# Gated delta-rule attention and adapter feed-forward over 128 sequences of 32 tokens

A Trainium2 kernel in raw Bass, and a series of changes to it. Each change is traced through the code, then its result is given.

The kernel handles 4096 tokens in eight chunks of 512 and loops over sixteen key heads with two value heads each. For each head the tensor engine projects q and k into PSUM, the scalar and vector engines form the convolution and SiLU, and per-sequence products go through `rows` and DRAM to GpSimd, which solves a triangular system into `mix`. A second stage projects v and z, applies the mix from `mixbuf`, normalises, projects out and adds into `acc`, and a feed-forward part follows. The sync engine issues most of the loads and stores. The engines are ordered by explicit semaphores, and most awaited counts grow with the chunk index `w`, the unit index `u` or the head index.

## The inputs

The reference program's inputs, by name, type and shape:

~~~text
x: float32 [128, 32, 256]
itok_B_1_198: int32 [128]
itok_B_0_6: int32 [128]
L0_cond_weights: float32 [200, 32, 32]
L0_attn_W_qkv: float32 [8192, 256]
L0_attn_W_z: float32 [4096, 256]
L0_attn_W_b: float32 [32, 256]
L0_attn_W_a: float32 [32, 256]
L0_attn_conv_w: float32 [8192, 1, 4]
L0_attn_dt_bias: float32 [32]
L0_attn_A_log: float32 [32]
L0_attn_norm_w: float32 [128]
L0_attn_W_out: float32 [256, 4096]
L0_cond2_W: float32 [256, 256]
L0_cond2_A: float32 [8, 16, 256]
L0_cond2_Bm: float32 [8, 256, 16]
L0_cond2_scalings: float32 [8]
L0_ffn_W1: float32 [1024, 256]
L0_ffn_W2: float32 [256, 1024]
L0_ffn_W3: float32 [1024, 256]
~~~

## The kernel

This version passes the check below. Parts that the changes do not touch are left out, as marked.

~~~python
from contextlib import ExitStack
import numpy as np
import concourse.bass as bass
from concourse import mybir
F32 = mybir.dt.float32
F32R = mybir.dt.float32r
I32 = mybir.dt.int32
U32 = mybir.dt.uint32
ALU = mybir.AluOpType
ACT = mybir.ActivationFunctionType
P = 128
B, T, HID = 128, 32, 256
NTOK = B * T
QB = P // T
NQUAD = NTOK // P
CH = 512
NCH = NTOK // CH
QC = CH // P
BC = CH // T
KH = HID // P
NKH, NVH, HD, TAPS = 16, 32, 128, 4
NV = NVH // NKH
NSETS = 200
RW = 2 * T + 2
NAD, RANK = 8, 16
FF = 1024
FT = FF // P
NU = NV * NCH
def build_program(nc, x, itok_set, itok_ad, cond_w, w_qk, w_vz, w_o, w_ab, gate_col, norm_w,
                  lora_w, lora_a, lora_b, scal_col, ad_col, w1, w3, w2, had, ident_in, out):
    with ExitStack() as ctx:
        def sb(name, shape, dt=F32):
            return ctx.enter_context(nc.sbuf_tensor(name, shape, dt))
        def sem(name):
            return ctx.enter_context(nc.semaphore(name))
        gathered_d = nc.dram_tensor("gathered_d", [B, T * T], F32, kind="Internal").ap()
        prods_d = nc.dram_tensor("prods_d", [NKH, B, T, RW], F32, kind="Internal").ap()
        mix_d = nc.dram_tensor("mix_d", [NKH, B, NV, T, T], F32, kind="Internal").ap()
        gates_d = nc.dram_tensor("gates_d", [2 * NVH, NTOK], F32, kind="Internal").ap()
        cums_d = nc.dram_tensor("cums_d", [B, NVH, T], F32, kind="Internal").ap()
# ... lines 41 to 81 left out
        def bank(name, n=1):
            return ctx.enter_context(nc.psum_tensor(name, [P, 512 * n], F32))
        psA, psB, psT, psO, psR, psS = (bank(n) for n in ("psA", "psB", "psT", "psO", "psR", "psS"))
        psW = bank("psW", 2)
        psRv = psR[:, 0:QC * RW].rearrange("p (q c) -> p q c", c=RW)
        psWv = psW[:, :].rearrange("p (q o) -> p q o", o=HID)
        ld_x, ld_idx, ld_gath, st_gath, ld_cw, ld_const, ld_gates = map(sem, (
            "ld_x", "ld_idx", "ld_gath", "st_gath", "ld_cw", "ld_const", "ld_gates"))
        ld_xs = [sem("ld_xs_even"), sem("ld_xs_odd")]
        st_prods = [sem("st_prods_even"), sem("st_prods_odd")]
        zero_cw, cond_mm, cond_hi, cond_lo, gate_mm, gate_ev, wab_split = map(sem, (
            "zero_cw", "cond_mm", "cond_hi", "cond_lo", "gate_mm", "gate_ev", "wab_split"))
        g_act, g_dve, g_sum, st_gates, st_cums, consts_set, zero_mix = map(sem, (
            "g_act", "g_dve", "g_sum", "st_gates", "st_cums", "consts_set", "zero_mix"))
        ld_wqk, ld_wvz, ld_wo, wqk_used, wvz_used, wqk_ready, wvz_ready = map(sem, (
            "ld_wqk", "ld_wvz", "ld_wo", "wqk_used", "wvz_used", "wqk_ready", "wvz_ready"))
        q_mm, k_mm, q_tap, k_tap, q_conv, k_conv, q_ready, k_ready, qk_chain = map(sem, (
            "q_mm", "k_mm", "q_tap", "k_tap", "q_conv", "k_conv", "q_ready", "k_ready", "qk_chain"))
        q_sq, prod_mm, rows_ev, ld_prods = map(sem, ("q_sq", "prod_mm", "rows_ev", "ld_prods"))
        ld_gk, diff_ready, dec_ready, solve_chain, mix_ready, st_mix, ld_mix = map(sem, (
            "ld_gk", "diff_ready", "dec_ready", "solve_chain", "mix_ready", "st_mix", "ld_mix"))
        v_mm, z_mm, v_tap, v_chain, v_conv, v_ready, v_tr, v_tok, z_ready = map(sem, (
            "v_mm", "z_mm", "v_tap", "v_chain", "v_conv", "v_ready", "v_tr", "v_tok", "z_ready"))
        o_mm, y_ready, y_sq, out_mm, ms_ready, rstd_ready, acc_done = map(sem, (
            "o_mm", "y_ready", "y_sq", "out_mm", "ms_ready", "rstd_ready", "acc_done"))
        ld_ffn, had_mm, had_ev, had_add, x1_tr, x1_ev, xa_mm, xa_ev, h_mm, h_ev = map(sem, (
            "ld_ffn", "had_mm", "had_ev", "had_add", "x1_tr", "x1_ev", "xa_mm", "xa_ev", "h_mm", "h_ev"))
        up_mm, lin_mm, up_act, hid_ready, ff_mm, ff_add, st_out, msk = map(sem, (
            "up_mm", "lin_mm", "up_act", "hid_ready", "ff_mm", "ff_add", "st_out", "msk"))
        cw_blk = solve[:, 0:NQUAD * P].rearrange("p (q d) -> p q d", d=P)
# ... lines 112 to 130 left out
        hT = solve[:, 4096:5120].rearrange("p (k n) -> p k n", k=KH)
        xa_m = solve[:, 5120:5632]
        up_s = [vT, vtok]
        maskb = sqq[:, 0:B]
        adi = gateT[:, 0:B].bitcast(I32)
        outs = yT[:, :, :].rearrange("p b n -> p (b n)").rearrange("p (q o) -> p q o", o=HID)
        waits_stood = sem("waits_stood")
        def alone(eng):
            eng.sem_inc(waits_stood, 1)
        block = ctx.enter_context(nc.Block())
        @block.sync
        def _(sp):
            sp.dma_start(idx[:, 0:1], itok_set).then_inc(ld_idx, 16)
            for dst, src in ((ident[:, :], ident_in), (nw[:, :], norm_w),
                             (small[0:2 * NVH, 0:2], gate_col)):
                sp.dma_start(dst, src).then_inc(ld_const, 16)
            sp.dma_start(wab_in, w_ab).then_inc(ld_const, 16)
            sp.dma_start(wqk_in[:, :], w_qk[0]).then_inc(ld_wqk, 16)
            sp.wait_ge(ld_gath, 16)
            sp.dma_start(gathered_d, gath).then_inc(st_gath, 16)
            sp.wait_ge(st_gath, 16)
            sp.dma_start(cw, gathered_d.rearrange("(q b) (c d) -> (b c) q d", b=QB, d=T)).then_inc(ld_cw, 16)
            xq = x.rearrange("(g q b) c h -> g (b c) q h", q=QC, b=QB)
            for p in range(2):
                sp.dma_start(xs[:, p], xq[p]).then_inc(ld_xs[p], 16)
            for g in range(2, NCH):
                sp.wait_ge(cond_mm, g - 1)
                sp.dma_start(xs[:, g % 2], xq[g]).then_inc(ld_xs[g % 2], 16)
            sp.dma_start(acc[:, :, :], x.rearrange("(q b) c h -> (b c) q h", b=QB)).then_inc(ld_x, 16)
            sp.wait_ge(g_dve, 4)
            sp.dma_start(gates_d, graw).then_inc(st_gates, 16)
            sp.wait_ge(st_gates, 16)
            sp.dma_start(gsum[0], gates_d[0:NVH].rearrange("h (b t) -> b h t", t=T)).then_inc(ld_gates, 16)
            sp.wait_ge(g_sum, 5)
            sp.dma_start(cums_d, gsum[1]).then_inc(st_cums, 16)
            sp.wait_ge(st_cums, 16)
            beta_v = gates_d[NVH:2 * NVH].rearrange("(k v) (b t) -> k b v t", v=NV, t=T)
            cums_v = cums_d.rearrange("b (k v) t -> k b v t", v=NV)
            def gate_rows(kk):
                sp.dma_start(gk[:, 0], cums_v[kk]).then_inc(ld_gk, 16)
                sp.dma_start(gk[:, 1], beta_v[kk]).then_inc(ld_gk, 16)
            def products(kk, w0):
                for c in range(NCH):
                    sp.wait_ge(rows_ev, w0 + c + 1)
                    sp.dma_start(prods_d[kk].rearrange("(c q b) t w -> c (b t) q w", q=QC, b=QB)[c],
                                 rows[:, c % 2]).then_inc(st_prods[c % 2], 16)
                for p in range(2):
                    sp.wait_ge(st_prods[p], (w0 + NCH) * 8)
            def load_prods(kk):
                sp.dma_start(solve[:, 0:T * RW],
                             prods_d[kk].rearrange("b t w -> b (t w)")).then_inc(ld_prods, 16)
            def store_mix(kk):
                sp.wait_ge(mix_ready, kk + 1)
                sp.dma_start(mix_d[kk].rearrange("b v s t -> b (v s t)"),
                             solve[:, X0:X0 + NV * T * T]).then_inc(st_mix, 16)
            def load_mix(kk):
                sp.wait_ge(st_mix, (kk + 1) * 16)
                src = mix_d[kk].rearrange("(q b) v s t -> b v s q t", b=QB)
                for b in range(QB):
                    for v in range(NV):
                        sp.dma_start(mixT[32 * b:32 * b + 32, v, :, 32 * b:32 * b + 32],
                                     src[b, v]).then_inc(ld_mix, 16)
            gate_rows(0)
            products(0, 0)
# ... lines 195 to 198 left out
            sp.wait_ge(wqk_ready, 1)
            sp.dma_start(wqk_in[:, :], w_qk[1]).then_inc(ld_wqk, 16)
            store_mix(0)
            sp.wait_ge(zero_mix, 1)
            load_mix(0)
            with sp.Fori(0, NKH - 1) as i:
                sp.wait_ge(mix_ready, i + 1)
                gate_rows(i + 1)
                products(i + 1, (i + 1) * NCH)
                load_prods(i + 1)
                sp.wait_ge(wvz_ready, i + 1)
                sp.dma_start(wvz_in[:, :], w_vz[i + 1]).then_inc(ld_wvz, 16)
                sp.dma_start(wo_in[:, :], w_o[i + 1]).then_inc(ld_wo, 16)
                sp.wait_ge(wqk_ready, i + 2)
                sp.dma_start(wqk_in[:, :], w_qk[i + 2]).then_inc(ld_wqk, 16)
                store_mix(i + 1)
                sp.wait_ge(o_mm, (i + 1) * NU)
                alone(sp)
                load_mix(i + 1)
            sp.wait_ge(o_mm, NKH * NU)
            for dst, src in ((w2a, w2), (hads, had), (lws, lora_w), (las, lora_a), (lbs, lora_b),
                             (w1s, w1), (w3s, w3)):
                sp.dma_start(dst, src).then_inc(ld_ffn, 16)
            sp.wait_ge(z_ready, NKH * NU)
            sp.wait_ge(y_ready, NKH * NU)
            sp.dma_start(adi, itok_ad.partition_broadcast(P)).then_inc(ld_ffn, 16)
            sp.dma_start(small[:, 2:3], scal_col).then_inc(ld_ffn, 16)
            sp.dma_start(small[:, 3:4], ad_col).then_inc(ld_ffn, 16)
            outq = out.rearrange("(c q b) t h -> c (b t) q h", q=QC, b=QB)
            with sp.Fori(0, NCH) as c:
# ... lines 229 to 232 left out
        def _(pool):
            pool.wait_ge(ld_idx, 16)
            pool.indirect_dma_start(gath, None, cond_w,
                                    bass.IndirectOffsetOnAxis(ap=idx[:, 0:1].bitcast(U32), axis=0)).then_inc(ld_gath, 16)
            pool.memset(cw_blk, 0.0).then_inc(zero_cw, 1)
            pool.memset(ones[:, :], 1.0)
            pool.memset(half[:, :], -0.5)
            pool.memset(rows[:, :, :, :], 0.0).then_inc(consts_set, 1)
            def split(hi, lo, full, ready, n_hi):
                pool.tensor_copy(hi, full).then_inc(solve_chain, 1)
                pool.wait_ge(solve_chain, n_hi)
                pool.tensor_tensor(lo, full, hi.bitcast(F32), ALU.subtract).then_inc(ready, 1)
            wab_hi = wvz_hi[:, 0:KH, :]
            wab_lo = wvz_lo[:, 0:KH, :]
            pool.wait_ge(ld_const, 16 * 4)
            split(wab_hi, wab_lo, wab_in, wab_split, 1)
            STEPS = T - 1
            def qk_weights(n, ch):
                pool.wait_ge(ld_wqk, (n + 1) * 16)
                alone(pool)
                pool.tensor_copy(taps_qk[:, :, :], wqk_in[:, 4 * P:4 * P + 8].rearrange("p (a b) -> p a b", a=2))
                split(wqk_hi[:, :, :], wqk_lo[:, :, :],
                      wqk_in[:, 0:4 * P].rearrange("p (a b) -> p a b", a=4), wqk_ready, ch + 1)
            def vz_weights(n, ch):
                pool.wait_ge(ld_wvz, (n + 1) * 16)
                pool.wait_ge(ld_wo, (n + 1) * 16)
                alone(pool)
                pool.tensor_copy(taps_v[:, :, :], wvz_in[:, 8 * P:8 * P + 8].rearrange("p (a b) -> p a b", a=2))
                pool.tensor_scalar(wo[:, :, :], wo_in[:, :].rearrange("p (v o) -> p v o", v=NV),
                                   nw[:, 0:1], None, ALU.mult)
                split(wvz_hi[:, :, :], wvz_lo[:, :, :],
                      wvz_in[:, 0:8 * P].rearrange("p (a b) -> p a b", a=8), wvz_ready, ch + 1)
            qk_weights(0, 1)
            pool.wait_ge(ld_gates, 16)
            for n, sh in enumerate((1, 2, 4, 8, 16)):
                a, b = gsum[n % 2], gsum[(n + 1) % 2]
# ... lines 269 to 274 left out
            pool.memset(mixbuf[:, :], 0.0).then_inc(zero_mix, 1)
            def differences(kk):
                pool.wait_ge(ld_gk, (kk + 1) * 32)
                for v in range(NV):
                    g = gk[:, 0, v, :]
                    pool.tensor_tensor(dec[:, v], g.unsqueeze(1).broadcast_to([P, T, T]),
                                       g.unsqueeze(2).broadcast_to([P, T, T]), ALU.subtract).then_inc(solve_chain, 1)
            def clamp(kk, base):
                pool.wait_ge(solve_chain, base + 2)
                alone(pool)
                pool.tensor_scalar(dec[:, :, :, :], dec[:, :, :, :], 0.0, None, ALU.min).then_inc(diff_ready, 1)
            def solve_parts(kk, base):
                done = [base]
                def link(ins):
                    ins.then_inc(solve_chain, 1)
                    done[0] += 1
                def after():
                    pool.wait_ge(solve_chain, done[0])
                def norms():
                    pool.wait_ge(ld_prods, (kk + 1) * 16)
                    alone(pool)
                    flat = solve[:, 0:T * RW]
                    diag = flat[:, 0:(T - 1) * (RW + 1) + 1:RW + 1]
                    pool.tensor_scalar(inv_norm[:, 0, :], diag, 1e-24, None, ALU.max)
                    link(pool.tensor_scalar(inv_norm[:, 1, :], prods[:, :, 2 * T], 1e-24, None, ALU.max))
                    after()
                    iv = inv_norm[:, :, :].rearrange("p a t -> p (a t)")
                    link(pool.tensor_tensor(iv, iv, half[:, :], ALU.pow))
                    after()
                    link(pool.tensor_tensor(prods[:, :, 0:2 * T], prods[:, :, 0:2 * T],
                                            inv_norm[:, 0, :].unsqueeze(2).broadcast_to([P, T, 2 * T]), ALU.mult))
                def scale():
                    after()
                    row = inv_norm[:, :, :].rearrange("p a t -> p (a t)")
                    link(pool.tensor_tensor(prods[:, :, 0:2 * T], prods[:, :, 0:2 * T],
                                            row.unsqueeze(1).broadcast_to([P, T, 2 * T]), ALU.mult))
                    after()
                    alone(pool)
                    link(pool.affine_select(out=prods[:, :, T:2 * T], in_=prods[:, :, T:2 * T], compare_op=ALU.is_ge,
                                            fill=0.0, base=0, pattern=[[-1, T], [1, T]], channel_multiplier=0))
                def decays():
                    after()
                    pool.wait_ge(dec_ready, kk + 1)
                    if_first_store(kk)
                    link(pool.tensor_tensor(mix[:, :, :, :], dec[:, :, :, :],
                                            prods[:, :, T:2 * T].unsqueeze(1).broadcast_to([P, NV, T, T]), ALU.mult))
                    after()
                    link(pool.tensor_tensor(dec[:, :, :, :], dec[:, :, :, :],
                                            prods[:, :, 0:T].unsqueeze(1).broadcast_to([P, NV, T, T]), ALU.mult))
                    after()
                    link(pool.tensor_tensor(dec[:, :, :, :], dec[:, :, :, :],
                                            gk[:, 1].unsqueeze(2).broadcast_to([P, NV, T, T]), ALU.mult))
                def step(r):
                    n = T - r
                    tmp = step_tmp[:, 0:NV * r * n].rearrange("p (v s t) -> p v s t", v=NV, s=r)
                    after()
                    link(pool.tensor_tensor(tmp, dec[:, :, 0:r, r].unsqueeze(3).broadcast_to([P, NV, r, n]),
                                            mix[:, :, r, r:T].unsqueeze(2).broadcast_to([P, NV, r, n]), ALU.mult))
                    after()
                    link(pool.tensor_tensor(mix[:, :, 0:r, r:T], mix[:, :, 0:r, r:T], tmp, ALU.subtract))
                def last():
                    after()
                    pool.tensor_tensor(mix[:, :, :, :], mix[:, :, :, :],
                                       gk[:, 1].unsqueeze(3).broadcast_to([P, NV, T, T]),
                                       ALU.mult).then_inc(mix_ready, 1)
                def if_first_store(kk_):
                    if not isinstance(kk_, int):
                        pool.wait_ge(st_mix, kk_ * 16)
                return [norms, scale, decays] + [lambda r=r: step(r) for r in range(T - 1, 0, -1)] + [last]
            N_PARTS = 3 + 2 + 3 + 2 * STEPS
            def rstd_of(u, par):
                pool.wait_ge(ms_ready, u + 1)
                pool.tensor_tensor(rstd[:, par, :], ms[:, par, :], half[:, 0:QC], ALU.pow).then_inc(rstd_ready, 1)
            base = 2
            differences(0)
# ... lines 350 to 352 left out
            base = base + 2 + N_PARTS
            pool.wait_ge(prod_mm, NCH)
            pool.wait_ge(k_conv, NCH)
            qk_weights(1, base)
            base += 1
            EACH = 1 + 2 + N_PARTS + 1
            with pool.Fori(0, NKH - 1) as i:
# ... lines 360 to 365 left out
                for j in range(NU):
                    rstd_of(i * NU + j, j % 2)
                    for part in parts[len(parts) * j // NU:len(parts) * (j + 1) // NU]:
                        part()
                pool.wait_ge(prod_mm, (i + 2) * NCH)
                pool.wait_ge(k_conv, (i + 2) * NCH)
                qk_weights(i + 2, b0 + 3 + N_PARTS)
# ... lines 373 to 377 left out
        def _(pe):
            def three(ps, hi, lo, k0, cols):
                n = 0
                for k in range(KH):
                    for w, m in ((hi, xhi), (lo, xhi), (hi, xlo)):
                        mm = pe.matmul(ps, w[:, k0 + k, :], m[:, k, cols], start=(n == 0), stop=(n == 3 * KH - 1))
                        n += 1
                return mm
            pe.wait_ge(zero_cw, 2)
            for g in range(NCH):
                pe.wait_ge(ld_xs[g % 2], 16 * (g // 2 + 1))
                if g:
                    pe.wait_ge(cond_hi, g)
                    pe.wait_ge(cond_lo, g)
                for k in range(KH):
                    for q in range(QC):
                        mm = pe.matmul((psA, psB)[k][:, q * P:(q + 1) * P], xs[:, g % 2, q, k * P:(k + 1) * P],
                                       cw_blk[:, g * QC + q, :], start=True, stop=True)
                mm.then_inc(cond_mm, 1)
# ... lines 397 to 405 left out
            def q_proj(w, c):
                pe.wait_ge(q_conv, w + 0) if not isinstance(w, int) or w > 0 else None
                three(psA[:, :], wqk_hi, wqk_lo, 0, bass.ds(c, CH)).then_inc(q_mm, 1)
            def k_proj(w, c):
                pe.wait_ge(k_conv, w + 0) if not isinstance(w, int) or w > 0 else None
                three(psB[:, :], wqk_hi, wqk_lo, KH, bass.ds(c, CH)).then_inc(k_mm, 1)
            def prods_of(w, par, first):
                pe.wait_ge(q_ready, w + 1)
                pe.wait_ge(k_ready, w + 1)
                if not first:
                    pe.wait_ge(rows_ev, w)
                for q in range(QC):
                    for b in range(QB):
                        t0 = q * P + b * T
                        pe.matmul(psRv[b * T:(b + 1) * T, q, 0:2 * T], qkT[:, par, 0, t0:t0 + T],
                                  qkT[:, par, :, t0:t0 + T], start=True, stop=True)
                pe.wait_ge(q_sq, w + 1)
                for q in range(QC):
                    mm = pe.matmul(psRv[:, q, 2 * T:2 * T + 1], sqq[:, q * P:(q + 1) * P], ones[:, 0:1],
                                   start=True, stop=True)
                mm.then_inc(prod_mm, 1)
            def stage1(w0, first):
                if first:
                    q_proj(0, 0)
                    k_proj(0, 0)
                else:
                    q_proj(w0, 0)
                    k_proj(w0, 0)
                with pe.Fori(0, NCH // 2 - 1) as c2:
                    for p in range(2):
                        w = c2 * 2 + (w0 + p)
                        q_proj(w + 1, c2 * (2 * CH) + (p + 1) * CH)
                        k_proj(w + 1, c2 * (2 * CH) + (p + 1) * CH)
                        prods_of(w, p, False)
                q_proj(w0 + (NCH - 1), (NCH - 1) * CH)
                k_proj(w0 + (NCH - 1), (NCH - 1) * CH)
                prods_of(w0 + (NCH - 2), 0, False)
                prods_of(w0 + (NCH - 1), 1, False)
            def v_proj(u, v, c):
                pe.wait_ge(v_conv, u)
                three(psA[:, :], wvz_hi, wvz_lo, 4 * v, bass.ds(c, CH)).then_inc(v_mm, 1)
            def z_proj(u, v, c):
                pe.wait_ge(z_ready, u)
                three(psB[:, :], wvz_hi, wvz_lo, 4 * v + 2, bass.ds(c, CH)).then_inc(z_mm, 1)
            def turn_v(u):
                pe.wait_ge(v_ready, u + 1)
                pe.wait_ge(v_tok, u)
                for q in range(QC):
                    mm = pe.transpose(psT[:, q * P:(q + 1) * P], vT[:, q * P:(q + 1) * P], ident[:, :])
                mm.then_inc(v_tr, 1)
            def apply_mix(u, v, c):
                pe.wait_ge(v_tok, u + 1)
                pe.wait_ge(y_ready, u)
                for q in range(QC):
                    mm = pe.matmul(psO[:, q * P:(q + 1) * P], vtok[:, q * P:(q + 1) * P],
                                   mixbuf[:, bass.ds(v * (NQUAD * P) + c + q * P, P)], start=True, stop=True)
                mm.then_inc(o_mm, 1)
            def out_proj(u, v, par):
                pe.wait_ge(y_sq, u + 1)
                pe.wait_ge(acc_done, u)
                for q in range(QC):
                    pe.matmul(psS[:, q:q + 1], ysq[:, q * P:(q + 1) * P], ones[:, 0:1], start=True, stop=True)
                for q in range(QC):
                    mm = pe.matmul(psWv[:, q, :], yT[:, par, q * P:(q + 1) * P], wo[:, v, :], start=True, stop=True)
                mm.then_inc(out_mm, 1)
            def stage2(i):
                u0 = i * NU
                pe.wait_ge(wvz_ready, i + 1)
                pe.wait_ge(ld_mix, (i + 1) * (16 * QB * NV))
                v_proj(u0, 0, 0)
                def slot(u, c, k, head, last):
                    if not last:
                        v_proj(u + 1, (k + 1) % 2, c + (CH if k % 2 else 0))
                    turn_v(u)
                    z_proj(u, k % 2, c)
                    apply_mix(u, k % 2, c)
                    if not head:
                        out_proj(u - 1, (k + 1) % 2, (k + 1) % 2)
                slot(u0, 0, 0, True, False)
                slot(u0 + 1, 0, 1, False, False)
                with pe.Fori(1, NCH - 1) as c:
                    for k in range(2):
                        slot(u0 + c * 2 + k, c * CH, k, False, False)
                slot(u0 + (NU - 2), (NCH - 1) * CH, 0, False, False)
                slot(u0 + (NU - 1), (NCH - 1) * CH, 1, False, True)
                out_proj(u0 + (NU - 1), 1, 1)
# ... lines 492 to 504 left out
            for c in range(NCH):
                n0 = c * CH
                pe.wait_ge(acc_done, NKH * NU)
                if c:
                    pe.wait_ge(h_mm, c)
# ... lines 510 to 550 left out
        def _(act):
# ... lines 552 to 555 left out
            act.sem_inc(gate_ev, 2) if False else None
            act.wait_ge(ld_cw, 16)
            for g in range(NCH):
                if g == 0:
                    act.activation(small[0:1, 6:7], small[0:1, 0:1], ACT.Copy).then_inc(gate_ev, 1)
                act.wait_ge(gate_mm, g + 1) if g else None
                ps = (psT, psO)[g % 2]
                if g == 0:
                    act.activation(small[0:1, 5:6], small[0:1, 0:1], ACT.Copy).then_inc(gate_ev, 1)
                    act.wait_ge(gate_mm, 1)
                act.activation(graw[:, g * CH:(g + 1) * CH], ps[0:2 * NVH, :], ACT.Copy).then_inc(gate_ev, 1)
# ... lines 567 to 569 left out
            act.activation(b_rows, b_rows, ACT.Sigmoid).then_inc(g_act, 1)
            act.activation(small[0:NVH, 4:5], small[0:NVH, 1:2], ACT.Exp).then_inc(g_act, 1)
            act.wait_ge(g_dve, 1)
            act.activation(gtmp[0:NVH], gtmp[0:NVH], ACT.Exp, scale=-1.0).then_inc(g_act, 1)
            act.wait_ge(g_act, 3)
            act.activation(gtmp[0:NVH], gtmp[0:NVH], ACT.Ln, bias=1.0).then_inc(g_act, 1)
            def silu_qk(w, par, first):
                for a, ps, mm, tap in ((0, psA, q_mm, q_tap), (1, psB, k_mm, k_tap)):
                    act.wait_ge(mm, w + 1)
                    if not first:
                        act.wait_ge((q_ready, k_ready)[a], w)
                    act.activation(conv[:, a, :], ps[:, :], ACT.Copy, scale=taps_qk[:, a, TAPS - 1:TAPS]).then_inc(tap, 1)
                for a, cv, rd in ((0, q_conv, q_ready), (1, k_conv, k_ready)):
                    act.wait_ge(cv, w + 1)
                    act.activation(qkT[:, par, 1 - a, :], conv[:, a, :], ACT.Silu).then_inc(rd, 1)
                act.wait_ge(q_ready, w + 1)
                if not first:
                    act.wait_ge(prod_mm, w)
                act.activation(sqq[:, :], qkT[:, par, 1, :], ACT.Square).then_inc(q_sq, 1)
            def rows_out(w, par, first):
                act.wait_ge(prod_mm, w + 1)
                if not first:
                    act.wait_ge(st_prods[par], (w - par) * 8)
                act.activation(rows[:, par, :, 0:2 * T + 1], psRv[:, :, 0:2 * T + 1], ACT.Copy).then_inc(rows_ev, 1)
            def stage1(w0, first):
                silu_qk(w0, 0, first)
                silu_qk(w0 + 1, 1, False)
                rows_out(w0, 0, first)
                with act.Fori(1, NCH // 2) as c2:
                    for p in range(2):
                        w = c2 * 2 + (w0 + p)
                        silu_qk(w, p, False)
                        rows_out(w - 1, 1 - p, False)
                rows_out(w0 + (NCH - 1), 1, False)
            def tap_v(u, v):
                act.wait_ge(v_mm, u + 1)
                act.wait_ge(v_ready, u)
                act.activation(conv[:, 0, :], psA[:, :], ACT.Copy, scale=taps_v[:, v, TAPS - 1:TAPS]).then_inc(v_tap, 1)
            def silu_v(u):
                act.wait_ge(v_conv, u + 1)
                act.wait_ge(v_tr, u)
                act.activation(vT[:, :], conv[:, 0, :], ACT.Silu).then_inc(v_ready, 1)
            def stage2(i):
                u0 = i * NU
                act.wait_ge(wvz_ready, i + 1)
                tap_v(u0, 0)
                silu_v(u0)
                def slot(u, k, last):
                    act.wait_ge(v_tr, u + 1)
                    act.wait_ge(o_mm, u)
                    act.activation(vtok[:, :], psT[:, :], ACT.Copy).then_inc(v_tok, 1)
                    if not last:
                        tap_v(u + 1, 1 - k)
                    act.wait_ge(z_mm, u + 1)
                    act.wait_ge(y_ready, u)
                    act.activation(gateT[:, :], psB[:, :], ACT.Silu).then_inc(z_ready, 1)
                    if not last:
                        silu_v(u + 1)
                    act.wait_ge(y_ready, u + 1)
                    act.wait_ge(out_mm, u)
                    act.activation(ysq[:, :], yT[:, k, :], ACT.Square).then_inc(y_sq, 1)
                with act.Fori(0, NCH - 1) as c:
                    for k in range(2):
                        slot(u0 + c * 2 + k, k, False)
                slot(u0 + (NU - 2), 0, False)
                slot(u0 + (NU - 1), 1, True)
            def decay_exp(kk):
                act.wait_ge(diff_ready, kk + 1)
                act.activation(dec[:, :, :, :], dec[:, :, :, :], ACT.Exp).then_inc(dec_ready, 1)
            act.wait_ge(wqk_ready, 1)
            act.wait_ge(consts_set, 1)
            stage1(0, True)
            decay_exp(0)
# ... lines 643 to 660 left out
        def _(dve):
            dve.wait_ge(zero_cw, 1)
            dve.wait_ge(ld_cw, 16)
            for b in range(QB):
                last = dve.tensor_copy(cw_blk[32 * b:32 * b + 32, :, 32 * b:32 * b + 32], cw[32 * b:32 * b + 32, :, :])
# ... lines 666 to 672 left out
            a_rows = graw[0:NVH]
            dve.wait_ge(ld_const, 16 * 4)
            dve.wait_ge(gate_ev, NCH + 2)
            dve.tensor_scalar(a_rows, a_rows, small[0:NVH, 0:1], None, ALU.add).then_inc(v_chain, 1)
            dve.wait_ge(v_chain, 1)
            dve.scalar_tensor_tensor(gtmp[0:NVH], a_rows, -1.0, a_rows, ALU.mult, ALU.max).then_inc(g_dve, 1)
            dve.wait_ge(g_act, 4)
            dve.scalar_tensor_tensor(a_rows, a_rows, 0.0, gtmp[0:NVH], ALU.max, ALU.add).then_inc(g_dve, 1)
            dve.wait_ge(g_dve, 2)
            dve.tensor_scalar(a_rows, a_rows, small[0:NVH, 4:5], -1.0, ALU.mult, ALU.mult).then_inc(g_dve, 1)
            dve.wait_ge(g_dve, 3)
            dve.tensor_copy(small[0:1, 6:7], ones[0:1, 0:1]).then_inc(g_dve, 1)
            def tap(dst, ps, w, j):
                d = dst.rearrange("p (b t) -> p b t", t=T)[:, :, j:T]
                s = ps[:, :].rearrange("p (b t) -> p b t", t=T)[:, :, 0:T - j]
                return dve.scalar_tensor_tensor(d, s, w[:, TAPS - 1 - j:TAPS - j], d, ALU.mult, ALU.add)
            def conv_qk(w):
                dve.wait_ge(q_tap, w + 1)
                tap(conv[:, 0, :], psA, taps_qk[:, 0, :], 1).then_inc(qk_chain, 1)
                dve.wait_ge(k_tap, w + 1)
                tap(conv[:, 1, :], psB, taps_qk[:, 1, :], 1).then_inc(qk_chain, 1)
                for n in range(2):
                    for a, ps in ((0, psA), (1, psB)):
                        dve.wait_ge(qk_chain, w * 4 + (2 * n + a + 1 if n == 0 else 3 + a))
                        ins = tap(conv[:, a, :], ps, taps_qk[:, a, :], 2 + n)
                        ins.then_inc(qk_chain if n == 0 else (q_conv, k_conv)[a], 1)
            def stage1(w0):
                with dve.Fori(0, NCH) as c:
                    conv_qk(c + w0)
            def conv_v(u, v):
                dve.wait_ge(v_tap, u + 1)
                for j in (1, 2, 3):
                    if j > 1:
                        dve.wait_ge(v_chain, u * 2 + j)
                    ins = tap(conv[:, 0, :], psA, taps_v[:, v, :], j)
                    ins.then_inc(v_chain if j < 3 else v_conv, 1)
            def gate_y(u, par, head):
                dve.wait_ge(o_mm, u + 1)
                dve.wait_ge(z_ready, u + 1)
                if not head:
                    dve.wait_ge(out_mm, u - 1)
                dve.tensor_tensor(yT[:, par, :], psO[:, :], gateT[:, :], ALU.mult).then_inc(y_ready, 1)
            def add_out(u, par, quad):
                dve.wait_ge(out_mm, u + 1)
                dve.tensor_scalar(ms[:, par, :], psS[:, 0:QC], 1.0 / HD, 1e-6, ALU.mult, ALU.add).then_inc(ms_ready, 1)
                dve.wait_ge(rstd_ready, u + 1)
                for q in range(QC):
                    a = acc[:, bass.ds(quad + q, 1), :].rearrange("p q o -> p (q o)")
                    last = dve.scalar_tensor_tensor(a, psWv[:, q, :], rstd[:, par, q:q + 1], a, ALU.mult, ALU.add)
                last.then_inc(acc_done, 1)
            def stage2(i):
                u0 = i * NU
                dve.wait_ge(wvz_ready, i + 1)
                conv_v(u0, 0)
                def slot(u, k, quad, head, last):
                    if not last:
                        conv_v(u + 1, 1 - k)
                    gate_y(u, k, head)
                    if not head:
                        add_out(u - 1, 1 - k, quad)
                slot(u0, 0, 0, True, False)
                slot(u0 + 1, 1, 0, False, False)
                with dve.Fori(1, NCH - 1) as c:
                    slot(u0 + c * 2, 0, c * QC - QC, False, False)
                    slot(u0 + c * 2 + 1, 1, c * QC, False, False)
                slot(u0 + (NU - 2), 0, (NCH - 2) * QC, False, False)
                slot(u0 + (NU - 1), 1, (NCH - 1) * QC, False, True)
                add_out(u0 + (NU - 1), 1, (NCH - 1) * QC)
            dve.wait_ge(ld_x, 16)
            dve.wait_ge(wqk_ready, 1)
            stage1(0)
            with dve.Fori(0, NKH - 1) as i:
                dve.wait_ge(wqk_ready, i + 2)
                alone(dve)
                stage1(i * NCH + NCH)
                stage2(i)
            stage2(NKH - 1)
            def lin(j, a):
                return a[:, j, :]
            for j in range(FT):
# ... lines 753 to 766 left out
            dve.wait_ge(ld_ffn, 16 * 10)
            dve.wait_ge(q_sq, NKH * NCH)
            dve.tensor_copy(ysq[:, 0:B], adi).then_inc(msk, 1)
            dve.wait_ge(msk, 1)
            dve.tensor_scalar(maskb, ysq[:, 0:B], small[:, 3:4], small[:, 2:3], ALU.is_equal, ALU.mult).then_inc(msk, 1)
            dve.wait_ge(msk, 2)
            for c in range(NCH):
# ... lines 774 to 792 left out
                dve.tensor_tensor(outs, psWv[:, :, :], acc[:, c * QC:(c + 1) * QC, :], ALU.add).then_inc(ff_add, 1)
def vz_gate(pool, i, out_mm, v_conv, nu, gate_mm):
    if isinstance(i, int) and i == 0:
        return
    pool.wait_ge(gate_mm, NCH)
    pool.wait_ge(out_mm, i * nu)
    pool.wait_ge(v_conv, i * nu)
def kernel(x, itok_B_1_198, itok_B_0_6, L0_cond_weights, L0_attn_W_qkv, L0_attn_W_z, L0_attn_W_b, L0_attn_W_a,
           L0_attn_conv_w, L0_attn_dt_bias, L0_attn_A_log, L0_attn_norm_w, L0_attn_W_out, L0_cond2_W, L0_cond2_A,
# ... lines 802 to 805 left out
    def tiles(w):
        return np.asarray(w).reshape(-1, HD, KH, P).transpose(0, 3, 2, 1)
# ... lines 808 to 846 left out
    for name, a in ins.items():
        a = c(a)
        arrays[f"in_{name}"] = a
        args.append(nc.dram_tensor(f"in_{name}", a.shape, mybir.dt.from_np(a.dtype), kind="ExternalInput").ap())
    args.append(nc.dram_tensor("out_0", (B, T, HID), F32, kind="ExternalOutput").ap())
# ... lines 852 to 855 left out
~~~

## The check

Each version is built for the chip and then run in the instruction-level simulator with its race detector on. The run must end, and the outputs must be finite and agree with the reference within bounds. A version can fail by a data race (a PSUM bank conflict among them), a semaphore race, a deadlock, NaN or inf, wrong values, a read of memory that it has not written, or a refusal by the build. The simulator fills memory that was never written with NaN and refuses most reads of bytes that still belong to an earlier tile.

## Change 1, to the kernel above

This one passes the check and is taken as given; some later changes start from it.

~~~diff
--- before.py
+++ after.py
@@ -98,8 +98,8 @@
         q_mm, k_mm, q_tap, k_tap, q_conv, k_conv, q_ready, k_ready, qk_chain = map(sem, (
             "q_mm", "k_mm", "q_tap", "k_tap", "q_conv", "k_conv", "q_ready", "k_ready", "qk_chain"))
         q_sq, prod_mm, rows_ev, ld_prods = map(sem, ("q_sq", "prod_mm", "rows_ev", "ld_prods"))
-        ld_gk, diff_ready, dec_ready, solve_chain, mix_ready, st_mix, ld_mix = map(sem, (
-            "ld_gk", "diff_ready", "dec_ready", "solve_chain", "mix_ready", "st_mix", "ld_mix"))
+        ld_gk, gk_free, diff_ready, dec_ready, solve_chain, mix_ready, st_mix, ld_mix = map(sem, (
+            "ld_gk", "gk_free", "diff_ready", "dec_ready", "solve_chain", "mix_ready", "st_mix", "ld_mix"))
         v_mm, z_mm, v_tap, v_chain, v_conv, v_ready, v_tr, v_tok, z_ready = map(sem, (
             "v_mm", "z_mm", "v_tap", "v_chain", "v_conv", "v_ready", "v_tr", "v_tok", "z_ready"))
         o_mm, y_ready, y_sq, out_mm, ms_ready, rstd_ready, acc_done = map(sem, (
~~~

## Change 2, on top of change 1

~~~diff
--- before.py
+++ after.py
@@ -134,9 +134,6 @@
         maskb = sqq[:, 0:B]
         adi = gateT[:, 0:B].bitcast(I32)
         outs = yT[:, :, :].rearrange("p b n -> p (b n)").rearrange("p (q o) -> p q o", o=HID)
-        waits_stood = sem("waits_stood")
-        def alone(eng):
-            eng.sem_inc(waits_stood, 1)
         block = ctx.enter_context(nc.Block())
         @block.sync
         def _(sp):
@@ -202,7 +199,7 @@
             sp.wait_ge(zero_mix, 1)
             load_mix(0)
             with sp.Fori(0, NKH - 1) as i:
-                sp.wait_ge(mix_ready, i + 1)
+                sp.wait_ge(gk_free, i + 1)
                 gate_rows(i + 1)
                 products(i + 1, (i + 1) * NCH)
                 load_prods(i + 1)
@@ -213,7 +210,6 @@
                 sp.dma_start(wqk_in[:, :], w_qk[i + 2]).then_inc(ld_wqk, 16)
                 store_mix(i + 1)
                 sp.wait_ge(o_mm, (i + 1) * NU)
-                alone(sp)
                 load_mix(i + 1)
             sp.wait_ge(o_mm, NKH * NU)
             for dst, src in ((w2a, w2), (hads, had), (lws, lora_w), (las, lora_a), (lbs, lora_b),
@@ -247,16 +243,16 @@
             pool.wait_ge(ld_const, 16 * 4)
             split(wab_hi, wab_lo, wab_in, wab_split, 1)
             STEPS = T - 1
+            PER = 2 + 1 + 1 + 1 + 1 + 2 + 1 + 1 + 1 + 1 + 2 * STEPS
+            PRE = 4
             def qk_weights(n, ch):
                 pool.wait_ge(ld_wqk, (n + 1) * 16)
-                alone(pool)
                 pool.tensor_copy(taps_qk[:, :, :], wqk_in[:, 4 * P:4 * P + 8].rearrange("p (a b) -> p a b", a=2))
                 split(wqk_hi[:, :, :], wqk_lo[:, :, :],
                       wqk_in[:, 0:4 * P].rearrange("p (a b) -> p a b", a=4), wqk_ready, ch + 1)
             def vz_weights(n, ch):
                 pool.wait_ge(ld_wvz, (n + 1) * 16)
                 pool.wait_ge(ld_wo, (n + 1) * 16)
-                alone(pool)
                 pool.tensor_copy(taps_v[:, :, :], wvz_in[:, 8 * P:8 * P + 8].rearrange("p (a b) -> p a b", a=2))
                 pool.tensor_scalar(wo[:, :, :], wo_in[:, :].rearrange("p (v o) -> p v o", v=NV),
                                    nw[:, 0:1], None, ALU.mult)
@@ -281,7 +277,6 @@
                                        g.unsqueeze(2).broadcast_to([P, T, T]), ALU.subtract).then_inc(solve_chain, 1)
             def clamp(kk, base):
                 pool.wait_ge(solve_chain, base + 2)
-                alone(pool)
                 pool.tensor_scalar(dec[:, :, :, :], dec[:, :, :, :], 0.0, None, ALU.min).then_inc(diff_ready, 1)
             def solve_parts(kk, base):
                 done = [base]
@@ -292,7 +287,6 @@
                     pool.wait_ge(solve_chain, done[0])
                 def norms():
                     pool.wait_ge(ld_prods, (kk + 1) * 16)
-                    alone(pool)
                     flat = solve[:, 0:T * RW]
                     diag = flat[:, 0:(T - 1) * (RW + 1) + 1:RW + 1]
                     pool.tensor_scalar(inv_norm[:, 0, :], diag, 1e-24, None, ALU.max)
@@ -309,7 +303,6 @@
                     link(pool.tensor_tensor(prods[:, :, 0:2 * T], prods[:, :, 0:2 * T],
                                             row.unsqueeze(1).broadcast_to([P, T, 2 * T]), ALU.mult))
                     after()
-                    alone(pool)
                     link(pool.affine_select(out=prods[:, :, T:2 * T], in_=prods[:, :, T:2 * T], compare_op=ALU.is_ge,
                                             fill=0.0, base=0, pattern=[[-1, T], [1, T]], channel_multiplier=0))
                 def decays():
@@ -337,6 +330,8 @@
                     pool.tensor_tensor(mix[:, :, :, :], mix[:, :, :, :],
                                        gk[:, 1].unsqueeze(3).broadcast_to([P, NV, T, T]),
                                        ALU.mult).then_inc(mix_ready, 1)
+                    pool.wait_ge(mix_ready, kk + 1)
+                    pool.tensor_copy(small[:, 7:8], ones[:, 0:1]).then_inc(gk_free, 1)
                 def if_first_store(kk_):
                     if not isinstance(kk_, int):
                         pool.wait_ge(st_mix, kk_ * 16)
@@ -417,7 +412,7 @@
                 for q in range(QC):
                     for b in range(QB):
                         t0 = q * P + b * T
-                        pe.matmul(psRv[b * T:(b + 1) * T, q, 0:2 * T], qkT[:, par, 0, t0:t0 + T],
+                        pe.matmul(psRv[b * T:(b + 1) * T, q, 0:2 * T], qkT[:, par, 1, t0:t0 + T],
                                   qkT[:, par, :, t0:t0 + T], start=True, stop=True)
                 pe.wait_ge(q_sq, w + 1)
                 for q in range(QC):
@@ -743,7 +738,6 @@
             stage1(0)
             with dve.Fori(0, NKH - 1) as i:
                 dve.wait_ge(wqk_ready, i + 2)
-                alone(dve)
                 stage1(i * NCH + NCH)
                 stage2(i)
             stage2(NKH - 1)
~~~

The change removes `alone`, makes the sync loop wait on a `gk_free` that `last` increments through a copy into `small[:, 7:8]`, and takes the stationary operand in `prods_of` from `qkT[:, par, 1]`. Two things are to be checked: whether `gk_free` reaches `i + 1` only after the last read of `gk`, and whether `psRv` receives the products that `norms` and `decays` expect.

`last` reads `gk[:, 1]` in the multiply that increments `mix_ready`, and the copy that increments `gk_free` stands behind `pool.wait_ge(mix_ready, kk + 1)`. The reads in `differences` and `decays` increment `solve_chain`, which `clamp` and the next `after()` await. So `gk_free` at `i + 1` lies behind every read of `gk` for head `i`, and this place holds.

`silu_qk` writes `qkT[:, par, 1 - a, :]` with `a` 0 for q and 1 for k, so index 0 holds k and index 1 holds q. The moving operand gives k in columns 0:32 and q in 32:64. With q stationary, element (s, s) is q·k, yet `norms` reads it as `diag`, the squared norm of k.

A negative q·k is raised to 1e-24 by `ALU.max`, and the power -0.5 turns that into 1e12. Row and column scaling then put factors of up to 1e24 into `dec` and 1e12 into `mix`. One `step` multiplies these to about 1e36, and another factor of 1e24 passes fp32's 3.4e38. `tmp`, a view of `step_tmp`, becomes infinite.

Verdict: it produces NaN or inf.

Result: the version produced NaN or inf.

~~~text
NonfiniteError: step_tmp has 1046 nonfinite elements, 6.809895833333333%
~~~

## Change 3, on top of change 1

~~~diff
--- before.py
+++ after.py
@@ -134,9 +134,6 @@
         maskb = sqq[:, 0:B]
         adi = gateT[:, 0:B].bitcast(I32)
         outs = yT[:, :, :].rearrange("p b n -> p (b n)").rearrange("p (q o) -> p q o", o=HID)
-        waits_stood = sem("waits_stood")
-        def alone(eng):
-            eng.sem_inc(waits_stood, 1)
         block = ctx.enter_context(nc.Block())
         @block.sync
         def _(sp):
@@ -202,7 +199,7 @@
             sp.wait_ge(zero_mix, 1)
             load_mix(0)
             with sp.Fori(0, NKH - 1) as i:
-                sp.wait_ge(mix_ready, i + 1)
+                sp.wait_ge(gk_free, i + 1)
                 gate_rows(i + 1)
                 products(i + 1, (i + 1) * NCH)
                 load_prods(i + 1)
@@ -213,7 +210,6 @@
                 sp.dma_start(wqk_in[:, :], w_qk[i + 2]).then_inc(ld_wqk, 16)
                 store_mix(i + 1)
                 sp.wait_ge(o_mm, (i + 1) * NU)
-                alone(sp)
                 load_mix(i + 1)
             sp.wait_ge(o_mm, NKH * NU)
             for dst, src in ((w2a, w2), (hads, had), (lws, lora_w), (las, lora_a), (lbs, lora_b),
@@ -247,16 +243,16 @@
             pool.wait_ge(ld_const, 16 * 4)
             split(wab_hi, wab_lo, wab_in, wab_split, 1)
             STEPS = T - 1
+            PER = 2 + 1 + 1 + 1 + 1 + 2 + 1 + 1 + 1 + 1 + 2 * STEPS
+            PRE = 4
             def qk_weights(n, ch):
                 pool.wait_ge(ld_wqk, (n + 1) * 16)
-                alone(pool)
                 pool.tensor_copy(taps_qk[:, :, :], wqk_in[:, 4 * P:4 * P + 8].rearrange("p (a b) -> p a b", a=2))
                 split(wqk_hi[:, :, :], wqk_lo[:, :, :],
                       wqk_in[:, 0:4 * P].rearrange("p (a b) -> p a b", a=4), wqk_ready, ch + 1)
             def vz_weights(n, ch):
                 pool.wait_ge(ld_wvz, (n + 1) * 16)
                 pool.wait_ge(ld_wo, (n + 1) * 16)
-                alone(pool)
                 pool.tensor_copy(taps_v[:, :, :], wvz_in[:, 8 * P:8 * P + 8].rearrange("p (a b) -> p a b", a=2))
                 pool.tensor_scalar(wo[:, :, :], wo_in[:, :].rearrange("p (v o) -> p v o", v=NV),
                                    nw[:, 0:1], None, ALU.mult)
@@ -281,7 +277,6 @@
                                        g.unsqueeze(2).broadcast_to([P, T, T]), ALU.subtract).then_inc(solve_chain, 1)
             def clamp(kk, base):
                 pool.wait_ge(solve_chain, base + 2)
-                alone(pool)
                 pool.tensor_scalar(dec[:, :, :, :], dec[:, :, :, :], 0.0, None, ALU.min).then_inc(diff_ready, 1)
             def solve_parts(kk, base):
                 done = [base]
@@ -290,9 +285,10 @@
                     done[0] += 1
                 def after():
                     pool.wait_ge(solve_chain, done[0])
+                def plain():
+                    pool.wait_ge(consts_set, 1)
                 def norms():
                     pool.wait_ge(ld_prods, (kk + 1) * 16)
-                    alone(pool)
                     flat = solve[:, 0:T * RW]
                     diag = flat[:, 0:(T - 1) * (RW + 1) + 1:RW + 1]
                     pool.tensor_scalar(inv_norm[:, 0, :], diag, 1e-24, None, ALU.max)
@@ -309,7 +305,6 @@
                     link(pool.tensor_tensor(prods[:, :, 0:2 * T], prods[:, :, 0:2 * T],
                                             row.unsqueeze(1).broadcast_to([P, T, 2 * T]), ALU.mult))
                     after()
-                    alone(pool)
                     link(pool.affine_select(out=prods[:, :, T:2 * T], in_=prods[:, :, T:2 * T], compare_op=ALU.is_ge,
                                             fill=0.0, base=0, pattern=[[-1, T], [1, T]], channel_multiplier=0))
                 def decays():
@@ -337,6 +332,8 @@
                     pool.tensor_tensor(mix[:, :, :, :], mix[:, :, :, :],
                                        gk[:, 1].unsqueeze(3).broadcast_to([P, NV, T, T]),
                                        ALU.mult).then_inc(mix_ready, 1)
+                    pool.wait_ge(mix_ready, kk + 1)
+                    pool.tensor_copy(small[:, 7:8], ones[:, 0:1]).then_inc(gk_free, 1)
                 def if_first_store(kk_):
                     if not isinstance(kk_, int):
                         pool.wait_ge(st_mix, kk_ * 16)
@@ -743,7 +740,6 @@
             stage1(0)
             with dve.Fori(0, NKH - 1) as i:
                 dve.wait_ge(wqk_ready, i + 2)
-                alone(dve)
                 stage1(i * NCH + NCH)
                 stage2(i)
             stage2(NKH - 1)
~~~

The change removes `alone` and `waits_stood`, adds an uncalled `plain`, and makes the sync loop wait on `gk_free`, which `last` increments through a copy into `small[:, 7:8]`. Two things are to be checked: whether `gk_free` reaches `i + 1` only after every read of `gk` for that head, and whether the waits beside the removed `alone` calls still order their engines' accesses.

`gate_rows(i + 1)` overwrites both halves of `gk` after `sp.wait_ge(gk_free, i + 1)`. For head `kk`, `differences` reads `gk[:, 0]` in two instructions, and `clamp` awaits `base + 2`. `decays` reads `gk[:, 1]` and links into `solve_chain`, which the next `after()` awaits. `last` reads `gk[:, 1]` and increments `mix_ready`, and the copy follows `pool.wait_ge(mix_ready, kk + 1)`. By the GPSIMD Engine Reference of the Trainium skill, an instruction completes only when all eight cores are done, so `gk_free` at `kk + 1` proves every read over. It also implies `mix_ready` at `kk + 1`, so `load_prods(i + 1)` still overwrites `solve` only after head `i` is solved. The copy waits only for the Pool instruction ahead of it and adds nothing to `solve_chain`, whose `N_PARTS` stays 3 + 2 + 3 + 62 = 70.

`alone` only incremented `waits_stood`; it moved no tensor data. Each wait still stands ahead of its access: `ld_wqk` before the `taps_qk` copy, `ld_wvz` and `ld_wo` before `taps_v` and `wo`, `base + 2` before the clamp, `ld_prods` before `diag`, `after()` before `affine_select`, `o_mm` before `load_mix(i + 1)`, and `wqk_ready` before `stage1`. Each of these accesses remains ordered as before.

Verdict: it passes the check.

Result: the version passed the check.

## Change 4, to the kernel above

~~~diff
--- before.py
+++ after.py
@@ -454,15 +454,15 @@
                     mm = pe.transpose(psT[:, q * P:(q + 1) * P], vT[:, q * P:(q + 1) * P], ident[:, :])
                 mm.then_inc(v_tr, 1)
             def apply_mix(u, v, c):
-                pe.wait_ge(v_tok, u + 1)
-                pe.wait_ge(y_ready, u)
+                pe.wait_ge(v_tok, u + 1 + 1)
+                pe.wait_ge(y_ready, u + 1)
                 for q in range(QC):
                     mm = pe.matmul(psO[:, q * P:(q + 1) * P], vtok[:, q * P:(q + 1) * P],
                                    mixbuf[:, bass.ds(v * (NQUAD * P) + c + q * P, P)], start=True, stop=True)
                 mm.then_inc(o_mm, 1)
             def out_proj(u, v, par):
                 pe.wait_ge(y_sq, u + 1)
-                pe.wait_ge(acc_done, u)
+                pe.wait_ge(acc_done, u + 1)
                 for q in range(QC):
                     pe.matmul(psS[:, q:q + 1], ysq[:, q * P:(q + 1) * P], ones[:, 0:1], start=True, stop=True)
                 for q in range(QC):
~~~

The change raises by one the counts of `v_tok` and `y_ready` that `apply_mix` awaits and the count of `acc_done` that `out_proj` awaits. Two things are to be checked: whether `v_tok` and `y_ready` can reach their new counts before `apply_mix(u, ...)` increments `o_mm`, and whether `acc_done` can reach `u + 1` before `out_proj(u, ...)` increments `out_mm`.

At `u` = 0 the tensor engine issues `v_proj(1)`, `turn_v(0)` and `z_proj(0)`, then reaches `apply_mix`, whose first line now awaits `v_tok` at 2. The scalar engine's `slot` for unit 0 copies `psT` into `vtok` and brings `v_tok` to 1. The second increment belongs to its `slot` for unit 1. Before that comes `act.wait_ge(y_ready, u + 1)` of unit 0, which needs `y_ready` at 1.

`gate_y(0)` on the vector engine supplies that count, but it first awaits `o_mm` at 1. `o_mm` becomes 1 with the last matmul of `apply_mix(0)`, behind the wait for `v_tok` at 2. PE waits for ACT, ACT for DVE, and DVE for PE. The new `y_ready` count closes a shorter circle through `gate_y(0)`, but its line comes second.

`out_proj(u)` now awaits `acc_done` at `u + 1`. That increment comes from `add_out(u)`, which awaits `out_mm` at `u + 1`, produced by `out_proj(u)` itself. This circle is closed too, but the first `out_proj` is issued in the slot after `apply_mix(0)`, so it is never reached.

Verdict: it deadlocks.

Result: the version deadlocked.

~~~text
DeadlockException: Deadlock detected!
simulate(): machine quiescent with 6 timeline(s) still parked — deadlock:
  Core 0: ACT waits for DVE, DVE waits for PE, PE waits for ACT.
  The program has branches, so an instruction said to be still to come may never run.
  Core 0: ACT is stuck at I-3252 (EventSemaphore, just before kernel.py:630): y_ready (Sem162) is 0 and must be >= 1. DVE I-3776 (TensorTensor, kernel.py:714) would add 1, but comes 1 instruction after I-3775, where DVE is stuck; 11 more instructions would add to it.
  Core 0: DVE is stuck at I-3775 (EventSemaphore, just before kernel.py:714): o_mm (Sem161) is 0 and must be >= 1. PE I-1578 (Matmult, kernel.py:460) would add 1, but comes 4 instructions after I-1574, where PE is stuck; 11 more instructions would add to it.
[cut]
~~~

## Change 5, on top of change 3

~~~diff
--- before.py
+++ after.py
@@ -85,10 +85,8 @@
         psW = bank("psW", 2)
         psRv = psR[:, 0:QC * RW].rearrange("p (q c) -> p q c", c=RW)
         psWv = psW[:, :].rearrange("p (q o) -> p q o", o=HID)
-        ld_x, ld_idx, ld_gath, st_gath, ld_cw, ld_const, ld_gates = map(sem, (
-            "ld_x", "ld_idx", "ld_gath", "st_gath", "ld_cw", "ld_const", "ld_gates"))
-        ld_xs = [sem("ld_xs_even"), sem("ld_xs_odd")]
-        st_prods = [sem("st_prods_even"), sem("st_prods_odd")]
+        ld_x, ld_idx, ld_gath, st_gath, ld_cw, ld_xs, ld_const, ld_gates = map(sem, (
+            "ld_x", "ld_idx", "ld_gath", "st_gath", "ld_cw", "ld_xs", "ld_const", "ld_gates"))
         zero_cw, cond_mm, cond_hi, cond_lo, gate_mm, gate_ev, wab_split = map(sem, (
             "zero_cw", "cond_mm", "cond_hi", "cond_lo", "gate_mm", "gate_ev", "wab_split"))
         g_act, g_dve, g_sum, st_gates, st_cums, consts_set, zero_mix = map(sem, (
@@ -97,7 +95,8 @@
             "ld_wqk", "ld_wvz", "ld_wo", "wqk_used", "wvz_used", "wqk_ready", "wvz_ready"))
         q_mm, k_mm, q_tap, k_tap, q_conv, k_conv, q_ready, k_ready, qk_chain = map(sem, (
             "q_mm", "k_mm", "q_tap", "k_tap", "q_conv", "k_conv", "q_ready", "k_ready", "qk_chain"))
-        q_sq, prod_mm, rows_ev, ld_prods = map(sem, ("q_sq", "prod_mm", "rows_ev", "ld_prods"))
+        q_sq, prod_mm, rows_ev, st_prods, ld_prods, prods_free = map(sem, (
+            "q_sq", "prod_mm", "rows_ev", "st_prods", "ld_prods", "prods_free"))
         ld_gk, gk_free, diff_ready, dec_ready, solve_chain, mix_ready, st_mix, ld_mix = map(sem, (
             "ld_gk", "gk_free", "diff_ready", "dec_ready", "solve_chain", "mix_ready", "st_mix", "ld_mix"))
         v_mm, z_mm, v_tap, v_chain, v_conv, v_ready, v_tr, v_tok, z_ready = map(sem, (
@@ -149,10 +148,10 @@
             sp.dma_start(cw, gathered_d.rearrange("(q b) (c d) -> (b c) q d", b=QB, d=T)).then_inc(ld_cw, 16)
             xq = x.rearrange("(g q b) c h -> g (b c) q h", q=QC, b=QB)
             for p in range(2):
-                sp.dma_start(xs[:, p], xq[p]).then_inc(ld_xs[p], 16)
+                sp.dma_start(xs[:, p], xq[p]).then_inc(ld_xs, 16)
             for g in range(2, NCH):
                 sp.wait_ge(cond_mm, g - 1)
-                sp.dma_start(xs[:, g % 2], xq[g]).then_inc(ld_xs[g % 2], 16)
+                sp.dma_start(xs[:, g % 2], xq[g]).then_inc(ld_xs, 16)
             sp.dma_start(acc[:, :, :], x.rearrange("(q b) c h -> (b c) q h", b=QB)).then_inc(ld_x, 16)
             sp.wait_ge(g_dve, 4)
             sp.dma_start(gates_d, graw).then_inc(st_gates, 16)
@@ -170,9 +169,8 @@
                 for c in range(NCH):
                     sp.wait_ge(rows_ev, w0 + c + 1)
                     sp.dma_start(prods_d[kk].rearrange("(c q b) t w -> c (b t) q w", q=QC, b=QB)[c],
-                                 rows[:, c % 2]).then_inc(st_prods[c % 2], 16)
-                for p in range(2):
-                    sp.wait_ge(st_prods[p], (w0 + NCH) * 8)
+                                 rows[:, c % 2]).then_inc(st_prods, 16)
+                sp.wait_ge(st_prods, 16 * (w0 + NCH))
             def load_prods(kk):
                 sp.dma_start(solve[:, 0:T * RW],
                              prods_d[kk].rearrange("b t w -> b (t w)")).then_inc(ld_prods, 16)
@@ -285,8 +283,6 @@
                     done[0] += 1
                 def after():
                     pool.wait_ge(solve_chain, done[0])
-                def plain():
-                    pool.wait_ge(consts_set, 1)
                 def norms():
                     pool.wait_ge(ld_prods, (kk + 1) * 16)
                     flat = solve[:, 0:T * RW]
@@ -382,7 +378,7 @@
                 return mm
             pe.wait_ge(zero_cw, 2)
             for g in range(NCH):
-                pe.wait_ge(ld_xs[g % 2], 16 * (g // 2 + 1))
+                pe.wait_ge(ld_xs, 16 * (g + 1))
                 if g:
                     pe.wait_ge(cond_hi, g)
                     pe.wait_ge(cond_lo, g)
@@ -414,7 +410,7 @@
                 for q in range(QC):
                     for b in range(QB):
                         t0 = q * P + b * T
-                        pe.matmul(psRv[b * T:(b + 1) * T, q, 0:2 * T], qkT[:, par, 0, t0:t0 + T],
+                        pe.matmul(psRv[b * T:(b + 1) * T, q, 0:2 * T], qkT[:, par, 1, t0:t0 + T],
                                   qkT[:, par, :, t0:t0 + T], start=True, stop=True)
                 pe.wait_ge(q_sq, w + 1)
                 for q in range(QC):
@@ -583,21 +579,21 @@
                 if not first:
                     act.wait_ge(prod_mm, w)
                 act.activation(sqq[:, :], qkT[:, par, 1, :], ACT.Square).then_inc(q_sq, 1)
-            def rows_out(w, par, first):
+            def rows_out(w, par, first, second):
                 act.wait_ge(prod_mm, w + 1)
-                if not first:
-                    act.wait_ge(st_prods[par], (w - par) * 8)
+                if not (first or second):
+                    act.wait_ge(st_prods, (w - 1) * 16)
                 act.activation(rows[:, par, :, 0:2 * T + 1], psRv[:, :, 0:2 * T + 1], ACT.Copy).then_inc(rows_ev, 1)
             def stage1(w0, first):
                 silu_qk(w0, 0, first)
                 silu_qk(w0 + 1, 1, False)
-                rows_out(w0, 0, first)
+                rows_out(w0, 0, first, False)
                 with act.Fori(1, NCH // 2) as c2:
                     for p in range(2):
                         w = c2 * 2 + (w0 + p)
                         silu_qk(w, p, False)
-                        rows_out(w - 1, 1 - p, False)
-                rows_out(w0 + (NCH - 1), 1, False)
+                        rows_out(w - 1, 1 - p, False, p == 0 and False)
+                rows_out(w0 + (NCH - 1), 1, False, False)
             def tap_v(u, v):
                 act.wait_ge(v_mm, u + 1)
                 act.wait_ge(v_ready, u)
~~~

The change merges each even/odd pair of `ld_xs` and `st_prods` semaphores into one, rewrites their waits, and takes the stationary operand in `prods_of` from `qkT[:, par, 1]`. Two things are to be checked: whether each count awaited on `ld_xs` and `st_prods` proves that the particular DMA needed has finished, and whether `psRv` receives the products that `norms` and `decays` expect.

`for p in range(2):` issues the loads of `xs[:, 0]` and `xs[:, 1]` with no wait between them, and both now add 16 to `ld_xs`. At `g` = 0 the tensor engine awaits `ld_xs` at 16 and then reads `xs[:, 0]`. Each load covers 128 partitions, so each of sixteen DMA engines adds 1 when its own share lands. Eight engines that have finished both shares give 16 while the other eight still owe parts of `xs[:, 0]`. The Trainium skill's page DMA: Bandwidth & Descriptors describes this case of two transfers in flight on one semaphore, and stale reads on trn2. The count does not identify the load, so the wait can pass too early.

`rows_out` has the same fault: at `w` = 2 it awaits 16 while stores 0 and 1 can both be in flight. The closing wait in `products` asks for the full sum and holds.

`psRv` is a further fault. Index 1 of `qkT` is q, so `diag` in `norms` becomes q·k instead of k·k. The conditioning loop over `g` runs before any `prods_of`, so `ld_xs` is met first.

Verdict: it fails with a semaphore race.

Result: the version failed with a semaphore race.

~~~text
SemaphoreRace: PE (I-956) waits for semaphore $105 ld_xs >= 16, which can be met by SP (I-62) (incremented it to 16) and also by SP (I-63) (incremented it to 32): on hardware the wait may pass after either.
~~~
